# A change to a kernel

A Trainium2 kernel in raw Bass. Each change is traced through the code before it is run; then its result is given, and at the end why.

## The inputs

From the reference program:

~~~python
kernel_name = 'mk_sandwich_d1_jaxref_r8_5b6e8d'
~~~

The reference program's inputs, by name, type and shape:

~~~text
L0_attn_x: float32 [1, 2048, 128]
L0_attn_W_DQ: float32 [128, 32]
L0_attn_W_UQ: float32 [32, 128]
L0_attn_W_QR: float32 [32, 64]
L0_attn_W_DKV: float32 [128, 32]
L0_attn_W_UK: float32 [32, 128]
L0_attn_W_UV: float32 [32, 128]
L0_attn_W_KR: float32 [128, 4]
L0_attn_W_O: float32 [128, 128]
L0_ffn_w1_w: float32 [512, 128]
L0_ffn_w1_s: float32 [512]
L0_ffn_w2_w: float32 [512, 128]
L0_ffn_w2_s: float32 [512]
L0_ffn_h1_w: float32 [512, 512]
L0_ffn_h1_s: float32 [512]
L0_ffn_h2_w: float32 [512, 512]
L0_ffn_h2_s: float32 [512]
L0_ffn_w3_w: float32 [128, 512]
L0_ffn_w3_s: float32 [128]
~~~

## The kernel

This version passes the check below. Parts that the changes do not touch are left out, as marked.

~~~python
from contextlib import ExitStack
import numpy as np
import concourse.bass as bass
from concourse import mybir
F32 = mybir.dt.float32
F32R = mybir.dt.float32r
BF16 = mybir.dt.bfloat16
ALU = mybir.AluOpType
ACT = mybir.ActivationFunctionType
S = 2048
D = 128
H, DH, DR = 16, 8, 4
DQK = DH + DR
LAT = 32
HID = 512
MB = HID // 128
TILE = 512
NT = S // TILE
NB = TILE // 128
KB = S // 128
NQ = H // 4
PARTS = 3
# ... lines 23 to 32 left out
STEPS = steps()
NSTEP = len(STEPS)
LAST = [NB * (t + 1) * (t + 2) // 2 for t in range(NT)]
EDGE = 7
LAG = 2
# ... lines 38 to 46 stand in the diff
            return stack.enter_context(nc.sbuf_tensor(name, shape, dt))
        def sem(name):
            return ctx.enter_context(nc.semaphore(name))
        x_sb = sb("x_sb", [128, KB, D])
        attn = sb("attn", [128, KB, D])
        id_sb = sb("id_sb", [128, 128])
        wo_sb = sb("wo_sb", [128, D])
        sc_sb = sb("sc_sb", [128, 4 * MB + 1])
        w12h = sb("w12h", [128, 2, HID], F32R)
        w12l = sb("w12l", [128, 2, HID], F32R)
        h12h = sb("h12h", [128, 2, MB, HID], F32R)
        h12l = sb("h12l", [128, 2, MB, HID], F32R)
        w3h = sb("w3h", [128, MB, D], F32R)
        w3l = sb("w3l", [128, MB, D], F32R)
        stat = sb("stat", [128, LNB, NB, 6])
# ... lines 62 to 73 stand in the diff
        v_quad = sb("v_quad", [128, KB, 4, VW], stack=att)
# ... lines 75 to 89 stand in the diff
        tab = sb("tab", [128, NT, 2, TILE], stack=proj)
        c_sb = [sb(f"c{i}_sb", [128, TILE], F32R, stack=proj) for i in range(2)]
        proj.close()
# ... lines 93 to 116 stand in the diff
        id_in = sem("id_in")
        wd_in = sem("wd_in")
        up_in = sem("up_in")
        late_in = sem("late_in")
# ... lines 121 to 124 left out
        stats_done = sem("stats_done")
        stats_seen = sem("stats_seen")
# ... lines 127 to 133 stand in the diff
        down_done = sem("down_done")
        c_hi = sem("c_hi")
# ... lines 136 to 149 left out
        exp_done = sem("exp_done")
        clip_done = sem("clip_done")
        pv_done = sem("pv_done")
        acc_zero = sem("acc_zero")
        acc_out = sem("acc_out")
        accT_done = sem("accT_done")
        rcp_done = sem("rcp_done")
        attn_done = sem("attn_done")
        lo_step = sem("lo_step")
        flag_mm = sem("flag_mm")
        flag_ready = sem("flag_ready")
# ... lines 161 to 167 stand in the diff
        xTh_ready = sem("xTh_ready")
        xTl_ready = sem("xTl_ready")
# ... lines 170 to 200 stand in the diff
        def quads(eng, step, tail):
            for s in range(EDGE):
                step(0, s)
# ... lines 204 to 212 left out
        def _(sp):
# ... lines 214 to 231 left out
            def load_q(quad, t):
                src = qk_dram[t][0, bass.ds(quad, 1)].rearrange("o i d h n -> (o i d) (h n)")
                sp.dma_start(q_st[:, t, :], src.unsqueeze(1).to_broadcast([PARTS * DQK, PARTS, 4 * TILE])).then_inc(q_in[t], 16)
            def load_k(quad, t):
                for i in range(PARTS):
                    src = qk_dram[t][1, bass.ds(quad, 1)].rearrange("o j d h n -> (o d) j (h n)")
# ... lines 238 to 242 left out
            def store_part(t, n, i):
                sp.wait_ge((part0, part1, part2)[i][n], t + 1)
                if n < 2:
                    dst = qk_dram[t][n, :, i, 0:DH]
                else:
                    dst = qk_dram[t][:, :, i, DH:DQK].rearrange("x q d h n -> (x q) d h n")
# ... lines 249 to 255 left out
            sp.dma_start(w_raw[:, 0:2 * HID].rearrange("p (g m) -> p g m", g=2), w12.rearrange("g p m -> p g m")).then_inc(ffnw_in[0], 16)
            sp.dma_start(w_raw[:, 2 * HID:2 * HID + MB * D].rearrange("p (k m) -> p k m", k=MB),
                         w3.rearrange("(k p) m -> p k m", p=128)).then_inc(ffnw_in[0], 16)
            sp.wait_ge(ffnw_split, 4)
            sp.dma_start(w_raw[:, :].rearrange("p (g k m) -> p g k m", g=2, k=MB),
                         h12.rearrange("g (k p) m -> p g k m", p=128)).then_inc(ffnw_in[1], 16)
            with sp.Fori(0, NQ - 1) as q:
                for t in range(NT - 1):
                    sp.wait_ge(scores_done, q * (2 * NSTEP) + 2 * LAST[t])
                    load_q(q + 1, t)
                for c in range(NT):
# ... lines 267 to 277 stand in the diff
            pool.memset(neg_half[:], -0.5).then_inc(filled, 1)
            pool.memset(v_all[:], 1.0).then_inc(filled, 1)
            pool.memset(zeros[:], 0.0).then_inc(filled, 1)
            pool.memset(ones_col[:], 1.0).then_inc(filled, 1)
            pool.wait_ge(filled, 4)
            def inverse_root(nth, slot):
                pool.wait_ge(var_ready, nth + 1)
                pool.tensor_tensor(rstd[:, slot, :], var_eps[:, slot, :], neg_half[:], ALU.pow).then_inc(rstd_ready, 1)
# ... lines 286 to 311 left out
            pool.tensor_copy(w3h[:], raw3).then_inc(ffnw_split, 1)
            pool.wait_ge(ffnw_split, 2)
            pool.tensor_tensor(w12l[:], raw12, w12h[:].bitcast(F32), ALU.subtract).then_inc(ffnw_split, 1)
            pool.tensor_tensor(w3l[:], raw3, w3h[:].bitcast(F32), ALU.subtract).then_inc(ffnw_split, 1)
            pool.wait_ge(ffnw_in[1], 16)
            pool.tensor_copy(h12h[:], rawh).then_inc(ffnw_split, 1)
            pool.wait_ge(ffnw_split, 5)
            pool.tensor_tensor(h12l[:], rawh, h12h[:].bitcast(F32), ALU.subtract).then_inc(ffnw_split, 1)
            with pool.Fori(0, NQ - 1) as q:
# ... lines 321 to 343 stand in the diff
                if n == 0:
                    act.wait_ge(rope_done, t + 1)
                    act.activation(parts[2][t % 2][:, 0, :], rope[2][:], ACT.Copy).then_inc(part0[2], 1)
                else:
                    second_part(2, t)
            def second_part(n, t):
                act.wait_ge(resid0[n], t + 1)
                act.activation(parts[n][t % 2][:, 1, :], resid[n][t % 2][:], ACT.Copy).then_inc(part1[n], 1)
# ... lines 352 to 380 left out
            def exps(q, s):
                t, kb, c0 = STEPS[s]
                wait(act, pv_done, q * NSTEP + (s - PBUF + 1))
                for half in range(2):
                    h = 2 * s + half
                    act.wait_ge(scores_done, q * (2 * NSTEP) + (h + 1))
                    slot = 2 * SLOT[h]
# ... lines 388 to 442 stand in the diff
                for n in range(NB):
                    i = dve.bn_stats(stat[:, slot, n, :], src(n))
                i.then_inc(stats_done, 1)
                dve.wait_ge(stats_done, nth + 1)
                if not isinstance(nth, int):
                    dve.sem_inc(stats_seen, 1)
                for n in range(NB):
                    i = dve.bn_aggr(mv[:, slot, n, :], stat[:, slot, n, :])
                i.then_inc(mv_done, 1)
                dve.wait_ge(mv_done, nth + 1)
                dve.tensor_scalar(var_eps[:, slot, :], mv[:, slot, :, 1], EPS, None, ALU.add).then_inc(var_ready, 1)
            def apply_x(dst, src, nth, slot):
                dve.wait_ge(rstd_ready, nth + 1)
                for n in range(NB):
                    i = dve.tensor_scalar(dst(n), src(n), mv[:, slot, n, 0:1], rstd[:, slot, n:n + 1], ALU.subtract, ALU.mult)
                return i
# ... lines 459 to 470 left out
            def residual(n, t):
                dve.wait_ge(part0[n], t + 1)
                wait(dve, part2[n], t - 1)
                src = ps[:, (B_QC, B_KC)[n], :] if n < 2 else rope[2][:]
# ... lines 475 to 480 left out
            for t in range(NT):
# ... lines 482 to 492 left out
                wait(dve, rope_done, t)
                dve.tensor_tensor(rope[0][:], ps[:, B_RA, :], tab[:, t, 0, :], ALU.mult)
                dve.tensor_tensor(rope[1][:], ps[:, B_RB, :], tab[:, t, 1, :], ALU.mult).then_inc(rope_mul, 1)
# ... lines 496 to 499 left out
            residual(2, NT - 1)
            dve.wait_ge(v_copied, NT)
# ... lines 502 to 507 stand in the diff
                p = p_sb[:, s % PBUF, 2 * half:2 * half + 2, :]
                if kb < NB * t:
# ... lines 510 to 517 left out
            def evacuate(q, t):
                dve.wait_ge(pv_done, q * NSTEP + LAST[t])
                wait(dve, accT_done, q * NT + t)
                dve.tensor_copy(acc_sb[:], ps[:, B_ACC + t % 2, :]).then_inc(acc_out, 1)
            def normalise(q, t):
                dve.wait_ge(accT_done, q * NT + (t + 1))
                bank = ps[:, B_ACC + t % 2, :].rearrange("p (n h v) -> p n h v", n=NB, h=4)
                dve.reciprocal(rcp[:], bank[:, :, :, DH]).then_inc(rcp_done, 1)
# ... lines 526 to 546 stand in the diff
                if s == 5 and not prev:
                    normalise(q - 1, NT - 1)
                if t > 0 and kb == 2:
                    evacuate(q, t - 1)
                if t > 0 and kb == 6:
# ... lines 552 to 624 stand in the diff
                for n in range(NB):
                    i = pe.transpose(ps[:, bank, n * 128:(n + 1) * 128], src(n), id_sb[:])
                return i
            def turn_x(t):
                pe.wait_ge(xn_ready, t + 1)
                wait(pe, xnT_ready, t)
# ... lines 631 to 659 left out
            def scores(q, h):
                s, half = h // 2, h % 2
                t, kb, c0 = STEPS[s]
                if kb == 0 and half == 0:
                    pe.wait_ge(q_in[t], (q + 1) * 16)
                if kb == NB * t and half == 0:
                    pe.wait_ge(k_in[t], (q + 1) * (16 * PARTS))
                wait(pe, exp_done, q * (2 * NSTEP) + SLOT_USED[h])
                for j in range(2):
                    head = (2 * half + j) * TILE
                    key = head + (kb % NB) * 128
                    i = pe.matmul(ps[:, 2 * SLOT[h] + j, c0:], k_st[:, kb // NB, key:key + 128],
                                  q_st[:, t, head + c0:head + TILE], start=True, stop=True)
# ... lines 673 to 678 stand in the diff
                if kb == 0:
                    wait(pe, attn_done, q * NT + (t - 1))
                for j in range(4):
                    i = pe.matmul(ps[32 * j:32 * j + VW, B_ACC + t % 2, c0:], v_quad[:, kb, j, :], p_sb[:, s % PBUF, j, c0:],
                                  start=(kb == 0), stop=(kb == NB * (t + 1) - 1))
                i.then_inc(pv_done, 1)
# ... lines 685 to 690 stand in the diff
                scores(q, 2 * s + 1)
                if s >= LAG:
# ... lines 693 to 695 left out
                t, kb, _ = STEPS[s]
                if s == 5 and not first:
# ... lines 698 to 776 stand in the diff
    import concourse.bacc as bacc
    from concourse.bass_utils import run_bass_kernel_spmd
    a = np.asarray
    content = np.arange(H * DH).reshape(NQ, 4, DH).transpose(0, 2, 1).reshape(-1)
    rope = np.arange(H * DR).reshape(NQ, 4, DR).transpose(0, 2, 1).reshape(-1)
# ... lines 782 to 788 left out
    arrays = {
# ... lines 790 to 792 left out
        "table": np.stack([np.tile(cos[dim], (2, 1)), np.tile(sin[dim], (2, 1))]).astype(np.float32),
# ... lines 794 to 799 left out
"scales": np.concatenate([a(v).reshape(-1, 128) for v in (L0_ffn_w1_s, L0_ffn_w2_s, L0_ffn_h1_s, L0_ffn_h2_s, L0_ffn_w3_s)]).T,
    }
    nc = bacc.Bacc("TRN2", target_bir_lowering=False, num_devices=1)
    ins, args = {}, {}
    for name, v in arrays.items():
        v = np.ascontiguousarray(v)
        ins["in_" + name] = v
        args[name] = nc.dram_tensor("in_" + name, v.shape, F32, kind="ExternalInput").ap()
    args["out"] = nc.dram_tensor("out", (1, S, D), F32, kind="ExternalOutput").ap()
# ... lines 809 to 811 left out
~~~

## The check

Each version is built for the chip and then run in the instruction-level simulator with its race detector on. The run must end, and the outputs must be finite and agree with the reference within bounds. A version can fail by a data race, a semaphore race, a deadlock, NaN or inf, wrong values, a read of memory that it has not written, or a refusal by the build. The simulator fills memory that was never written with NaN and refuses most reads of bytes that still belong to an earlier tile. The race detector takes semaphore waits and drains, with what follows from them, as order. Queue order serves between TensorE's matmuls and transposes, except in the row-tile case below; on another engine it does not order a compute instruction's write after an earlier compute instruction's read, whatever the distance. It also counts as data races, when nothing orders them, two engines on one PSUM bank and 32-partition quadrant, reads included; two matmuls from different row tiles of one tiling mode into one bank and quadrant; and two Pool instructions in which different Q7 cores both read or both write the same 16 partitions, the cores being counted from each operand's start partition. A wait on an engine's compute instruction covers its earlier compute instructions. Most reads of SBUF or PSUM bytes last written under another tensor's name are refused, padding included.

## Change 1, to the kernel above

~~~diff
--- before.py
+++ after.py
@@ -38,9 +38,27 @@
 SLOT = [h % SLOTS for h in range(2 * NSTEP)]
 SLOT_USED = [max(u for u in range(h - 2 * NSTEP, h) if SLOT[u % (2 * NSTEP)] == SLOT[h]) + 1 for h in range(2 * NSTEP)]
 LNB = 4
-LN2_ORDER = [("att", 0), ("att", 1), ("ffn", 0), ("ffn", 1), ("att", 2), ("att", 3), ("ffn", 2), ("ffn", 3)]
+LN2_ORDER = [("att", 0), ("ffn", 0), ("att", 1), ("att", 2), ("ffn", 1), ("ffn", 2), ("att", 3), ("ffn", 3)]
 LN2_NTH = {what: NT + n for n, what in enumerate(LN2_ORDER)}
 LN2_SLOT = {what: (NT + n) % LNB for n, what in enumerate(LN2_ORDER)}
+FFN_PLAN = [("h1", 1, 0), ("h1", 2, 0), ("h1", 3, 0), ("gate", 0, 1), ("up", 0, 1), ("h2", 0, 0), ("gate", 1, 1), ("up", 1, 1),
+            ("h2", 1, 0), ("gate", 2, 1), ("up", 2, 1), ("h2", 2, 0), ("h2", 3, 0), ("gate", 3, 1), ("up", 3, 1),
+            ("down", 0, 0), ("h1", 0, 1)]
+FF_BANKS = 6
+def ffn_counts():
+    signals = {"mm": ("gate", "up", "h1", "h2", "down"), "act": ("gate", "h1", "h2", "down"), "dve": ("gate", "up"),
+               "low": ("h1", "h2"), "u": ("up",)}
+    at, total = {}, {}
+    for kind, tiles in (("first", (1,)), ("mid", (0, 1)), ("last", (0,))):
+        for name, stages in signals.items():
+            n = 0
+            for pos, (stage, m, tile) in enumerate(FFN_PLAN):
+                if tile in tiles:
+                    n += stage in stages
+                    at[kind, name, pos] = n
+            total[kind, name] = n
+    return at, total
+AT, TOTAL = ffn_counts()
 def build(nc, x, wdown, wup, table, ident, mask, wo, w12, h12, w3, scales, out):
     with ExitStack() as ctx:
         def sb(name, shape, dt=F32, stack=ctx):
@@ -62,12 +80,27 @@
         mv = sb("mv", [128, LNB, NB, 2])
         var_eps = sb("var_eps", [128, LNB, NB])
         rstd = sb("rstd", [128, LNB, NB])
-        nb = sb("nb", [128, LNB, NB])
         neg_half = sb("neg_half", [128, NB])
         lo_max = sb("lo_max", [128, 6])
         lo_any = sb("lo_any", [128, 1])
         ones_col = sb("ones_col", [128, 1])
         lo_flag = sb("lo_flag", [1, 1])
+        half_sc = sb("half_sc", [128, 2, MB])
+        split = ExitStack()
+        parts = [[sb(f"part{n}{b}", [128, PARTS, TILE], BF16, stack=split) for b in range(2)] for n in range(3)]
+        resid = [[sb(f"resid{n}{b}", [128, TILE], stack=split) for b in range(2)] for n in range(3)]
+        rope = [sb(f"rope{i}", [128, TILE], stack=split) for i in range(3)]
+        split.close()
+        x1 = sb("x1", [128, KB, D])
+        yb = sb("yb", [128, 2, NB, D])
+        attnT = sb("attnT", [128, TILE])
+        xn2 = sb("xn2", [128, 2, NB, D])
+        xTh = sb("xTh", [128, S], F32R)
+        xTl = sb("xTl", [128, S], F32R)
+        y_sb = sb("y_sb", [128, TILE])
+        acc_sb = sb("acc_sb", [128, TILE])
+        rcp = sb("rcp", [128, NB, 4])
+        o_y = sb("o_y", [128, NB, D])
         att = ExitStack()
         w_raw = sb("w_raw", [128, 2 * MB * HID], stack=att)
         v_all = sb("v_all", [128, KB, NQ, 4 * VW], stack=att)
@@ -75,15 +108,10 @@
         k_st = sb("k_st", [ROWS, NT, 4 * TILE], BF16, stack=att)
         q_st = sb("q_st", [ROWS, NT, 4 * TILE], BF16, stack=att)
         msk = sb("msk", [128, 128], stack=att)
-        acc_sb = sb("acc_sb", [128, TILE], stack=att)
-        rcp = sb("rcp", [128, NB, 4], stack=att)
         zeros = sb("zeros", [128, NB * 4 * VW], stack=att)
         wd_sb = sb("wd_sb", [128, 3 * 128], stack=att)
         up_raw = sb("up_raw", [128, 512], stack=att)
         up_sb = sb("up_sb", [128, 512], F32R, stack=att)
-        parts = [[sb(f"part{n}{b}", [128, PARTS, TILE], BF16, stack=att) for b in range(2)] for n in range(3)]
-        resid = [[sb(f"resid{n}{b}", [128, TILE], stack=att) for b in range(2)] for n in range(3)]
-        rope = [sb(f"rope{i}", [128, TILE], stack=att) for i in range(3)]
         proj = ExitStack()
         xn = sb("xn", [128, KB, D], stack=proj)
         xnT = sb("xnT", [128, 2, TILE], stack=proj)
@@ -93,24 +121,18 @@
         p_sb = sb("p_sb", [128, PBUF, 4, TILE], stack=att)
         att.close()
         ffn = ExitStack()
-        x1 = sb("x1", [128, KB, D], stack=ffn)
-        yb = sb("yb", [128, 2, NB, D], stack=ffn)
-        attnT = sb("attnT", [128, 2, TILE], stack=ffn)
-        xn2 = sb("xn2", [128, 2, NB, D], stack=ffn)
-        xTh = sb("xTh", [128, S], F32R, stack=ffn)
-        xTl = sb("xTl", [128, S], F32R, stack=ffn)
-        g_h = [[sb(f"g{i}{j}h", [128, MB, TILE], F32R, stack=ffn) for j in range(2)] for i in range(2)]
-        g_l = [[sb(f"g{i}{j}l", [128, MB, TILE], F32R, stack=ffn) for j in range(2)] for i in range(2)]
-        g_f = [sb(f"gf{i}", [128, TILE], stack=ffn) for i in range(3)]
-        s_f = [sb(f"sf{i}", [128, TILE], stack=ffn) for i in range(2)]
+        g_h = [sb(f"g{i}h", [128, MB, TILE], F32R, stack=ffn) for i in range(3)]
+        g_l = [sb(f"g{i}l", [128, MB, TILE], F32R, stack=ffn) for i in range(3)]
+        g_f = [sb(f"gf{i}", [128, TILE], stack=ffn) for i in range(4)]
+        t_f = [sb(f"tf{i}", [128, TILE], stack=ffn) for i in range(2)]
+        r_f = [sb(f"rf{i}", [128, TILE], stack=ffn) for i in range(2)]
         u_f = [sb(f"uf{i}", [128, TILE], stack=ffn) for i in range(2)]
-        y_sb = [sb(f"y_sb{i}", [128, TILE], stack=ffn) for i in range(2)]
         ffn.close()
         ps = ctx.enter_context(nc.psum_tensor("ps", [128, 8, TILE], F32))
         B_TR, B_C, B_RA, B_RB, B_QC, B_KC, B_V = 0, 1, 3, 4, 5, 6, 7
         B_ACC = 6
-        B_AT, B_WO, B_T2 = 0, 2, 6
-        FF_BANKS, B_YT = 6, 6
+        B_MID = [7, 6, 6, 6]
+        B_FLAG, B_XT, B_YT = 7, 6, 7
         qk_dram = [nc.dram_tensor(f"qk_parts{t}", [2, NQ, PARTS, DQK, 4, TILE], BF16).ap() for t in range(NT)]
         x_in = [sem(f"x_in{t}") for t in range(NT)]
         tab_in = [sem(f"tab_in{t}") for t in range(NT)]
@@ -127,7 +149,7 @@
         mv_done = sem("mv_done")
         var_ready = sem("var_ready")
         rstd_ready = sem("rstd_ready")
-        nb_ready = sem("nb_ready")
+        scales_ready = sem("scales_ready")
         xn_ready = sem("xn_ready")
         tr_done = sem("tr_done")
         xnT_ready = sem("xnT_ready")
@@ -161,7 +183,9 @@
         at_done = sem("at_done")
         attnT_ready = sem("attnT_ready")
         wo_done = sem("wo_done")
-        yb_ready = sem("yb_ready")
+        y_copied = sem("y_copied")
+        ln_sub = sem("ln_sub")
+        ln_mul = sem("ln_mul")
         x1_ready = sem("x1_ready")
         xn2_ready = sem("xn2_ready")
         t2_done = sem("t2_done")
@@ -170,31 +194,39 @@
         ff_mm = sem("ff_mm")
         ff_act = sem("ff_act")
         ff_dve = sem("ff_dve")
-        gh_ready = sem("gh_ready")
-        g_ready = sem("g_ready")
+        g_low = sem("g_low")
+        u_low = sem("u_low")
         uh_ready = sem("uh_ready")
         yT_done = sem("yT_done")
         o_ready = sem("o_ready")
+        oy_copied = sem("oy_copied")
         o_out = sem("o_out")
         block = ctx.enter_context(nc.Block())
         DOWNS, UPS = 4, 5
         OUTS = 3 * PARTS
         FILLS = 6
-        plan = [("up", a, m, g) for a in range(2) for m in range(MB) for g in range(2)]
-        plan += [("h1", a, m, 0) for a in range(2) for m in range(MB)]
-        plan += [("h2", a, m, 0) for a in range(2) for m in range(MB)]
-        plan += [("down", a, 0, 0) for a in range(2)]
-        reader = []
-        count = {"act": 0, "dve": 0}
-        for stage, a, m, g in plan:
-            e = "dve" if (stage, g) == ("up", 1) else "act"
-            count[e] += 1
-            reader.append((e, count[e]))
-        N_MM, N_ACT, N_DVE = len(plan), count["act"], count["dve"]
-        N_G = 3 * 2 * MB
-        N_GH = 2 * 2 * MB
-        def g_count(stage, a, m):
-            return {"up": 0, "h1": 2 * MB, "h2": 4 * MB}[stage] + a * MB + m + 1
+        def ffn_tiles(eng, segment):
+            segment(-1, "first", None)
+            segment(0, "mid", "first")
+            with eng.Fori(1, NT - 1) as t:
+                segment(t, "mid", "mid")
+            segment(NT - 1, "last", "mid")
+        def products(kind):
+            return [(pos, stage, m) for pos, (stage, m, _) in enumerate(FFN_PLAN) if (kind, "mm", pos) in AT]
+        def base(name, t):
+            return 0 if isinstance(t, int) and t < 0 else t * TOTAL["mid", name] + TOTAL["first", name]
+        def done(name, t, kind, prev, pos, before=False):
+            if not before:
+                return base(name, t) + AT[kind, name, pos] if (kind, name, pos) in AT else None
+            if prev is None or (prev, name, pos) not in AT:
+                return None
+            return base(name, t) - (TOTAL[prev, name] - AT[prev, name, pos])
+        def gelu_buffer(pos):
+            return [p for p, (stage, _, _) in enumerate(FFN_PLAN) if stage in ("h1", "h2")].index(pos) % len(g_f)
+        def earlier(stages, pos, step, n_all):
+            order = [p for p, (stage, _, _) in enumerate(FFN_PLAN) if stage in stages]
+            i = order.index(pos) - step
+            return order[i % n_all], i < 0
         def wait(eng, semaphore, value):
             if not isinstance(value, int) or value > 0:
                 eng.wait_ge(semaphore, value)
@@ -267,11 +299,14 @@
                     sp.wait_ge(scores_done, q * (2 * NSTEP) + 2 * (LAST[NT - 2] + NB * (c + 1)))
                     load_k(q + 1, c)
                 load_q(q + 1, NT - 1)
-            with sp.Fori(0, NT // 2) as u:
-                for a in range(2):
-                    sp.wait_ge(o_ready, u * 2 + a + 3)
-                    sp.dma_start(out.rearrange("o (n p) d -> p (o n) d", p=128)[:, bass.ds((u * 2 + a) * NB, NB), :],
-                                 x1[:, bass.ds((u * 2 + a) * NB, NB), :]).then_inc(o_out, 16)
+            out_t = out.rearrange("o (n p) d -> p (o n) d", p=128)
+            def store(t):
+                sp.dma_start(out_t[:, bass.ds(t * NB, NB), :], x1[:, bass.ds(t * NB, NB), :]).then_inc(o_out, 16)
+            with sp.Fori(0, NT - 1) as t:
+                sp.wait_ge(o_ready, t + 1)
+                store(t)
+            sp.wait_ge(o_ready, NT)
+            store(NT - 1)
             sp.wait_ge(o_out, 16 * NT)
         @block.gpsimd
         def _(pool):
@@ -321,23 +356,45 @@
                 for c in range(NT):
                     pool.wait_ge(pv_done, q * NSTEP + (LAST[NT - 2] + NB * (c + 1)))
                     v_stage(q + 1, c).then_inc(v_in, 1)
-            def add_x1(t):
-                pool.wait_ge(yb_ready, t + 1)
-                pool.tensor_tensor(x1[:, NB * t:NB * (t + 1), :], x_sb[:, NB * t:NB * (t + 1), :], yb[:, t % 2, :, :], ALU.add).then_inc(x1_ready, 1)
-            for nth, what in enumerate(LN2_ORDER):
-                stage, t = what
-                if (stage, t % 2) == ("ffn", 0):
-                    add_x1(t)
-                    add_x1(t + 1)
-                inverse_root(NT + nth, (NT + nth) % LNB)
-            pool.sem_inc(o_ready, 2)
-            with pool.Fori(0, NT // 2) as u:
-                for a in range(2):
-                    tile = u * 2 + a
-                    inverse_root(3 * NT + tile, a)
-                    pool.wait_ge(yb_ready, NT + tile + 1)
-                    o = x1[:, bass.ds(tile * NB, NB), :]
-                    pool.tensor_tensor(o, o, yb[:, a, :, :], ALU.add).then_inc(o_ready, 1)
+            def normalised_add(dst, res, src, y, slot, nth, ready):
+                pool.tensor_tensor(y, src, mv[:, slot, :, 0:1].to_broadcast([128, NB, D]), ALU.subtract).then_inc(ln_sub, 1)
+                pool.wait_ge(ln_sub, nth + 1)
+                pool.tensor_tensor(y, y, rstd[:, slot, :].unsqueeze(2).to_broadcast([128, NB, D]), ALU.mult).then_inc(ln_mul, 1)
+                pool.wait_ge(ln_mul, nth + 1)
+                pool.tensor_tensor(dst, res, y, ALU.add).then_inc(ready, 1)
+            def root(what):
+                inverse_root(LN2_NTH[what], LN2_SLOT[what])
+            def make_x1(t):
+                y, blocks = yb[:, t % 2, :, :], slice(NB * t, NB * (t + 1))
+                pool.wait_ge(rstd_ready, LN2_NTH["att", t] + 1)
+                normalised_add(x1[:, blocks, :], x_sb[:, blocks, :], y, y, LN2_SLOT["att", t], t, x1_ready)
+            root(("att", 0))
+            make_x1(0)
+            root(("ffn", 0))
+            root(("att", 1))
+            make_x1(1)
+            root(("att", 2))
+            root(("ffn", 1))
+            make_x1(2)
+            def gpsimd_segment(t, kind, prev):
+                for pos, stage, m in products(kind):
+                    if stage == "up":
+                        pool.wait_ge(uh_ready, done("u", t, kind, prev, pos))
+                        pool.tensor_tensor(g_l[0][:, m, :], u_f[m % 2][:], g_h[0][:, m, :].bitcast(F32), ALU.subtract).then_inc(u_low, 1)
+                        if isinstance(t, int) and t == 0 and m == 1:
+                            root(("ffn", 3))
+                if kind == "first":
+                    root(("ffn", 2))
+                    root(("att", 3))
+                    make_x1(3)
+                else:
+                    inverse_root(3 * NT + t, 0)
+                if kind == "mid":
+                    pool.wait_ge(rstd_ready, t + (3 * NT + 1))
+                    pool.wait_ge(oy_copied, t + 1)
+                    o = x1[:, bass.ds(t * NB, NB), :]
+                    normalised_add(o, o, o_y[:], o_y[:], 0, t + NT, o_ready)
+            ffn_tiles(pool, gpsimd_segment)
         @block.scalar
         def _(act):
             def rope_part(n, t):
@@ -388,55 +445,33 @@
                     act.activation(p_sb[:, s % PBUF, 2 * half:2 * half + 2, c0:], ps[:, slot:slot + 2, c0:],
                                    ACT.Exp, scale=SCALE).then_inc(exp_done, 1)
             quads(act, exps, lambda: None)
-            def copy_attnT(t):
-                act.wait_ge(at_done, t + 1)
-                wait(act, wo_done, t - 1)
-                act.activation(attnT[:, t % 2, :], ps[:, B_AT + t % 2, :], ACT.Copy).then_inc(attnT_ready, 1)
-            def apply_ln(dst, src, slot):
-                for n in range(NB):
-                    i = act.activation(dst[:, n, :], src[:, n * D:(n + 1) * D], ACT.Identity, bias=nb[:, slot, n:n + 1], scale=rstd[:, slot, n:n + 1])
-                return i
-            def normalise_attn(t):
-                act.wait_ge(nb_ready, t + 1)
-                wait(act, x1_ready, t - 1)
-                apply_ln(yb[:, t % 2], ps[:, B_WO + t, :], LN2_SLOT["att", t]).then_inc(yb_ready, 1)
-            def ffn_input_hi(t):
-                act.wait_ge(t2_done, t + 1)
-                act.activation(xTh[:, t * TILE:(t + 1) * TILE], ps[:, B_T2 + t % 2, :], ACT.Copy).then_inc(xTh_ready, 1)
-            for t in range(NT):
-                copy_attnT(t)
-            for t in (0, 2):
-                normalise_attn(t)
-                normalise_attn(t + 1)
-                ffn_input_hi(t)
-                ffn_input_hi(t + 1)
-            act.sem_inc(ff_act, 1)
-            act.wait_ge(late_in, 48)
-            with act.Fori(0, NT // 2) as u:
-                n_s = n_g = 0
-                for o, (stage, a, m, g) in enumerate(plan):
-                    bank = o % FF_BANKS
-                    if (stage, g) == ("up", 1):
+            act.wait_ge(scales_ready, 1)
+            def scalar_segment(t, kind, prev):
+                for pos, stage, m in products(kind):
+                    if stage == "up":
                         continue
-                    act.wait_ge(ff_mm, u * N_MM + (o + 1))
-                    if stage == "up":
-                        act.wait_ge(ff_dve, u * N_DVE + (1 + max(0, n_s - 1)))
-                        act.activation(s_f[n_s % 2][:], ps[:, bank, :], ACT.Silu, scale=sc_sb[:, m:m + 1]).then_inc(ff_act, 1)
-                        n_s += 1
+                    act.wait_ge(ff_mm, done("mm", t, kind, prev, pos))
+                    bank = ps[:, pos % FF_BANKS, :]
+                    if stage == "gate":
+                        other, before = earlier(("gate",), pos, 2, MB)
+                        used = done("dve", t, kind, prev, other, before)
+                        if used is not None:
+                            act.wait_ge(ff_dve, used)
+                        act.activation(t_f[m % 2][:], bank, ACT.Tanh, scale=half_sc[:, 0, m:m + 1]).then_inc(ff_act, 1)
                     elif stage == "down":
-                        act.activation(y_sb[a][:], ps[:, bank, :], ACT.Copy, scale=sc_sb[:, 4 * MB:4 * MB + 1]).then_inc(ff_act, 1)
+                        if not isinstance(t, int) or t > 0:
+                            act.wait_ge(yT_done, t)
+                        act.activation(y_sb[:], bank, ACT.Copy, scale=sc_sb[:, 4 * MB:4 * MB + 1]).then_inc(ff_act, 1)
                     else:
-                        k = {"h1": 2, "h2": 3}[stage]
-                        gen = {"h1": 1, "h2": 0}[stage]
-                        act.wait_ge(g_ready, u * N_G + (2 * MB + max(0, n_g - 2)))
-                        act.activation(g_f[n_g % 3][:], ps[:, bank, :], ACT.Gelu, scale=sc_sb[:, k * MB + m:k * MB + m + 1])
-                        act.activation(g_h[gen][a][:, m, :], ps[:, bank, :], ACT.Gelu, scale=sc_sb[:, k * MB + m:k * MB + m + 1]).then_inc(ff_act, 1)
-                        n_g += 1
-                for a in range(2):
-                    tile = u * 2 + a
-                    act.wait_ge(nb_ready, NT + tile + 1)
-                    act.wait_ge(o_ready, u * 2 + (a + 1))
-                    apply_ln(yb[:, a], ps[:, B_YT + a, :], a).then_inc(yb_ready, 1)
+                        k, gen = {"h1": (2, 1), "h2": (3, 2)}[stage]
+                        other, before = earlier(("h1", "h2"), pos, len(g_f), 2 * MB)
+                        used = done("low", t, kind, prev, other, before)
+                        if used is not None:
+                            act.wait_ge(g_low, used)
+                        scale = sc_sb[:, k * MB + m:k * MB + m + 1]
+                        act.activation(g_f[gelu_buffer(pos)][:], bank, ACT.Gelu, scale=scale)
+                        act.activation(g_h[gen][:, m, :], bank, ACT.Gelu, scale=scale).then_inc(ff_act, 1)
+            ffn_tiles(act, scalar_segment)
         @block.vector
         def _(dve):
             def stats(src, nth, slot):
@@ -502,6 +537,8 @@
             dve.wait_ge(resid0[1], NT)
             dve.memset(ps[:, B_ACC:B_ACC + 2, :], 0.0).then_inc(acc_zero, 1)
             dve.wait_ge(late_in, 48)
+            dve.tensor_scalar(half_sc[:, 0, :], sc_sb[:, 0:MB], 0.5, None, ALU.mult)
+            dve.scalar_tensor_tensor(half_sc[:, 1, :], sc_sb[:, 0:MB], 0.5, sc_sb[:, MB:2 * MB], ALU.mult, ALU.mult).then_inc(scales_ready, 1)
             def clip(q, s, half):
                 t, kb, c0 = STEPS[s]
                 dve.wait_ge(exp_done, q * (2 * NSTEP) + (2 * s + half + 1))
@@ -526,21 +563,54 @@
                 dve.wait_ge(rcp_done, q * NT + (t + 1))
                 dst = attn[:, NB * t:NB * (t + 1), bass.ds(q * (4 * DH), 4 * DH)].rearrange("p n (h v) -> p n h v", h=4)
                 dve.tensor_tensor(dst, bank[:, :, :, 0:DH], rcp[:].unsqueeze(3).to_broadcast([128, NB, 4, DH]), ALU.mult).then_inc(attn_done, 1)
-            def lo_of_weights():
+            def largest_lo(n):
                 dve.wait_ge(ffnw_split, 6)
                 pieces = [w12l[:, 0, :], w12l[:, 1, :], w3l[:].rearrange("p k m -> p (k m)")]
                 pieces += [h12l[:, g, :, :].rearrange("p k m -> p (k m)") for g in range(2)]
-                for n, w in enumerate(pieces):
-                    i = dve.tensor_reduce(lo_max[:, n:n + 1], w.bitcast(F32), mybir.AxisListType.X, ALU.max, apply_absolute_value=True)
-                i.then_inc(lo_step, 1)
-                dve.wait_ge(lo_step, 1)
+                dve.tensor_reduce(lo_max[:, n:n + 1], pieces[n].bitcast(F32), mybir.AxisListType.X, ALU.max,
+                                  apply_absolute_value=True).then_inc(lo_step, 1)
+            def any_lo():
+                dve.wait_ge(lo_step, 5)
                 dve.tensor_reduce(lo_max[:, 5:6], lo_max[:, 0:5], mybir.AxisListType.X, ALU.max).then_inc(lo_step, 1)
-                dve.wait_ge(lo_step, 2)
+                dve.wait_ge(lo_step, 6)
                 dve.tensor_scalar(lo_any[:], lo_max[:, 5:6], 0.0, None, ALU.is_gt).then_inc(lo_step, 1)
+            def copy_attnT(t):
+                dve.wait_ge(at_done, t + 1)
+                wait(dve, wo_done, t)
+                dve.tensor_copy(attnT[:], ps[:, B_MID[t], :]).then_inc(attnT_ready, 1)
+            def take_y(t):
+                dve.wait_ge(wo_done, t + 1)
+                wait(dve, x1_ready, t - 1)
+                dve.tensor_copy(yb[:, t % 2, :, :].rearrange("p n d -> p (n d)"), ps[:, B_MID[t], :]).then_inc(y_copied, 1)
+                dve.wait_ge(y_copied, t + 1)
+                stats(lambda n: yb[:, t % 2, n, :], LN2_NTH["att", t], LN2_SLOT["att", t])
+            def stats_ffn(t):
+                dve.wait_ge(x1_ready, t + 1)
+                stats(lambda n: x1[:, t * NB + n, :], LN2_NTH["ffn", t], LN2_SLOT["ffn", t])
+            def norm_ffn(t):
+                wait(dve, t2_done, t - 1)
+                apply_x(lambda n: xn2[:, t % 2, n, :], lambda n: x1[:, t * NB + n, :], LN2_NTH["ffn", t], LN2_SLOT["ffn", t]).then_inc(xn2_ready, 1)
+            def ffn_input(t):
+                cols = slice(t * TILE, (t + 1) * TILE)
+                dve.wait_ge(t2_done, t + 1)
+                dve.tensor_copy(xTh[:, cols], ps[:, B_XT, :]).then_inc(xTh_ready, 1)
+                dve.wait_ge(xTh_ready, t + 1)
+                dve.tensor_tensor(xTl[:, cols], ps[:, B_XT, :], xTh[:, cols].bitcast(F32), ALU.subtract).then_inc(xTl_ready, 1)
+            def copy_flag():
+                dve.wait_ge(flag_mm, 1)
+                dve.tensor_copy(lo_flag[:], ps[0:1, B_FLAG, 0:1]).then_inc(flag_ready, 1)
+            vector_extra = {(1, 3 + n): [(largest_lo, n)] for n in range(5)}
+            vector_extra.update({
+                (2, 0): [(any_lo,)], (2, 7): [(copy_flag,)], (2, 8): [(copy_attnT, 0)], (2, 10): [(take_y, 0)],
+                (3, 0): [(stats_ffn, 0)], (3, 1): [(norm_ffn, 0)], (3, 8): [(ffn_input, 0)], (3, 9): [(copy_attnT, 1)],
+                (3, 11): [(take_y, 1)], (3, 12): [(copy_attnT, 2)], (3, 14): [(take_y, 2)], (3, 15): [(stats_ffn, 1)]})
             def vector_step(q, s):
                 t, kb, c0 = STEPS[s]
                 for half in range(2):
                     clip(q, s, half)
+                if isinstance(q, int) and q == NQ - 1:
+                    for what, *args in vector_extra.get((t, kb), []):
+                        what(*args)
                 prev = isinstance(q, int) and q == 0
                 if s == 2 and not prev:
                     evacuate(q - 1, NT - 1)
@@ -552,73 +622,47 @@
                     normalise(q, t - 1)
             def vector_tail():
                 evacuate(NQ - 1, NT - 1)
-                normalise(NQ - 1, NT - 1)
             quads(dve, vector_step, vector_tail)
-            def minus_mean(nth, slot):
-                dve.wait_ge(rstd_ready, nth + 1)
-                dve.scalar_tensor_tensor(nb[:, slot, :], mv[:, slot, :, 0], -1.0, rstd[:, slot, :], ALU.mult, ALU.mult).then_inc(nb_ready, 1)
-            def stats_att(t):
-                dve.wait_ge(wo_done, t + 1)
-                stats(lambda n: ps[:, B_WO + t, n * D:(n + 1) * D], LN2_NTH["att", t], LN2_SLOT["att", t])
-            def stats_ffn(t):
-                dve.wait_ge(x1_ready, t + 1)
-                stats(lambda n: x1[:, t * NB + n, :], LN2_NTH["ffn", t], LN2_SLOT["ffn", t])
-            def norm_ffn(t):
-                wait(dve, t2_done, t - 1)
-                apply_x(lambda n: xn2[:, t % 2, n, :], lambda n: x1[:, t * NB + n, :], LN2_NTH["ffn", t], LN2_SLOT["ffn", t]).then_inc(xn2_ready, 1)
-            def ffn_input_lo(t):
-                dve.wait_ge(xTh_ready, t + 1)
-                cols = slice(t * TILE, (t + 1) * TILE)
-                dve.tensor_tensor(xTl[:, cols], ps[:, B_T2 + t % 2, :], xTh[:, cols].bitcast(F32), ALU.subtract).then_inc(xTl_ready, 1)
-            stats_att(0)
-            stats_att(1)
-            minus_mean(LN2_NTH["att", 0], LN2_SLOT["att", 0])
-            minus_mean(LN2_NTH["att", 1], LN2_SLOT["att", 1])
-            stats_ffn(0)
-            stats_ffn(1)
-            lo_of_weights()
-            norm_ffn(0)
-            norm_ffn(1)
-            stats_att(2)
-            stats_att(3)
-            ffn_input_lo(0)
-            ffn_input_lo(1)
-            minus_mean(LN2_NTH["att", 2], LN2_SLOT["att", 2])
-            minus_mean(LN2_NTH["att", 3], LN2_SLOT["att", 3])
-            stats_ffn(2)
-            stats_ffn(3)
-            norm_ffn(2)
-            norm_ffn(3)
-            ffn_input_lo(2)
-            ffn_input_lo(3)
-            dve.wait_ge(flag_mm, 1)
-            dve.tensor_copy(lo_flag[:], ps[0:1, B_AT, 0:1]).then_inc(flag_ready, 1)
-            dve.sem_inc(ff_dve, 1)
-            with dve.Fori(0, NT // 2) as u:
-                n_g = n_u = 0
-                for o, (stage, a, m, g) in enumerate(plan):
-                    bank = o % FF_BANKS
-                    if (stage, g) == ("up", 1):
-                        full = u_f[n_u % 2]
-                        dve.wait_ge(ff_mm, u * N_MM + (o + 1))
-                        dve.wait_ge(ff_act, u * N_ACT + (1 + reader[o - 1][1]))
-                        dve.scalar_tensor_tensor(full[:], ps[:, bank, :], sc_sb[:, MB + m:MB + m + 1], s_f[n_u % 2][:],
-                                                 ALU.mult, ALU.mult).then_inc(ff_dve, 1)
-                        n_u += 1
-                        dve.wait_ge(ff_dve, u * N_DVE + (1 + n_u))
-                        dve.tensor_copy(g_h[0][a][:, m, :], full[:]).then_inc(uh_ready, 1)
-                        dve.wait_ge(uh_ready, u * N_DVE + n_u)
-                        dve.tensor_tensor(g_l[0][a][:, m, :], full[:], g_h[0][a][:, m, :].bitcast(F32), ALU.subtract).then_inc(g_ready, 1)
+            between = {
+                (-1, 4): [(norm_ffn, 1)], (-1, 7): [(normalise, NQ - 1, NT - 1), (ffn_input, 1)], (-1, 10): [(copy_attnT, 3)],
+                (-1, 16): [(stats_ffn, 2), (norm_ffn, 2), (take_y, 3)],
+                (0, 1): [(ffn_input, 2)], (0, 7): [(stats_ffn, 3)], (0, 10): [(norm_ffn, 3)], (0, 16): [(ffn_input, 3)]}
+            def vector_segment(t, kind, prev):
+                for pos, stage, m in products(kind):
+                    bank = ps[:, pos % FF_BANKS, :]
+                    if stage == "gate":
+                        dve.wait_ge(ff_act, done("act", t, kind, prev, pos))
+                        dve.scalar_tensor_tensor(r_f[m % 2][:], t_f[m % 2][:], 1.0, bank, ALU.add, ALU.mult).then_inc(ff_dve, 1)
+                    elif stage == "up":
+                        dve.wait_ge(ff_mm, done("mm", t, kind, prev, pos))
+                        dve.wait_ge(ff_dve, done("dve", t, kind, prev, pos - 1))
+                        other, before = earlier(("up",), pos, 2, MB)
+                        used = done("u", t, kind, prev, other, before)
+                        if used is not None:
+                            dve.wait_ge(u_low, used)
+                        dve.scalar_tensor_tensor(u_f[m % 2][:], bank, half_sc[:, 1, m:m + 1], r_f[m % 2][:], ALU.mult, ALU.mult).then_inc(ff_dve, 1)
+                        dve.wait_ge(ff_dve, done("dve", t, kind, prev, pos))
+                        dve.tensor_copy(g_h[0][:, m, :], u_f[m % 2][:]).then_inc(uh_ready, 1)
                     elif stage in ("h1", "h2"):
-                        gen = {"h1": 1, "h2": 0}[stage]
-                        dve.wait_ge(ff_act, u * N_ACT + (1 + reader[o][1]))
-                        dve.tensor_tensor(g_l[gen][a][:, m, :], g_f[n_g % 3][:], g_h[gen][a][:, m, :].bitcast(F32), ALU.subtract).then_inc(g_ready, 1)
-                        n_g += 1
-                    elif stage == "down":
-                        tile = u * 2 + a
-                        dve.wait_ge(yT_done, tile + 1)
-                        stats(lambda n: ps[:, B_YT + a, n * D:(n + 1) * D], 3 * NT + tile, a)
-                        minus_mean(3 * NT + tile, a)
+                        gen = {"h1": 1, "h2": 2}[stage]
+                        dve.wait_ge(ff_act, done("act", t, kind, prev, pos))
+                        dve.tensor_tensor(g_l[gen][:, m, :], g_f[gelu_buffer(pos)][:], g_h[gen][:, m, :].bitcast(F32),
+                                          ALU.subtract).then_inc(g_low, 1)
+                    if isinstance(t, int):
+                        for what, *args in between.get((t, pos), []):
+                            what(*args)
+                if kind != "first":
+                    dve.wait_ge(yT_done, t + 1)
+                    if not isinstance(t, int) or t > 0:
+                        dve.wait_ge(o_ready, t)
+                    if kind == "mid":
+                        dve.tensor_copy(o_y[:].rearrange("p n d -> p (n d)"), ps[:, B_YT, :]).then_inc(oy_copied, 1)
+                    stats(lambda n: ps[:, B_YT, n * D:(n + 1) * D], t + 3 * NT, 0)
+            ffn_tiles(dve, vector_segment)
+            last = slice(NB * (NT - 1), NB * NT)
+            apply_x(lambda n: o_y[:, n, :], lambda n: ps[:, B_YT, n * D:(n + 1) * D], 4 * NT - 1, 0).then_inc(ln_mul, 1)
+            dve.wait_ge(ln_mul, 2 * NT)
+            dve.tensor_tensor(x1[:, last, :], x1[:, last, :], o_y[:], ALU.add).then_inc(o_ready, 1)
         @block.tensor
         def _(pe):
             def transpose4(bank, src):
@@ -673,6 +717,8 @@
                 i.then_inc(scores_done, 1)
             def weigh(q, s):
                 t, kb, c0 = STEPS[s]
+                if isinstance(q, int) and q == 0 and s == 0:
+                    pe.wait_ge(acc_zero, 1)
                 pe.wait_ge(clip_done, q * (2 * NSTEP) + (2 * s + 2))
                 if kb == NB * t:
                     pe.wait_ge(v_in, q * NT + (t + 1))
@@ -685,6 +731,32 @@
             def turn(q, t):
                 pe.wait_ge(acc_out, q * NT + (t + 1))
                 transpose4(B_ACC + t % 2, lambda n: acc_sb[:, n * 128:(n + 1) * 128]).then_inc(accT_done, 1)
+            def turn_attn(t):
+                pe.wait_ge(attn_done, (NQ - 1) * NT + t + 1)
+                if B_MID[t] == B_FLAG:
+                    pe.wait_ge(flag_ready, 1)
+                transpose4(B_MID[t], lambda n: attn[:, t * NB + n, :]).then_inc(at_done, 1)
+            def project(t):
+                pe.wait_ge(late_in, 48)
+                pe.wait_ge(attnT_ready, t + 1)
+                for n in range(NB):
+                    i = pe.matmul(ps[:, B_MID[t], n * D:(n + 1) * D], attnT[:, n * 128:(n + 1) * 128], wo_sb[:], start=True, stop=True)
+                i.then_inc(wo_done, 1)
+            def turn_x1(t, bank_free):
+                pe.wait_ge(*bank_free)
+                pe.wait_ge(xn2_ready, t + 1)
+                transpose4(B_XT, lambda n: xn2[:, t % 2, n, :]).then_inc(t2_done, 1)
+            def flag_sum():
+                pe.wait_ge(lo_step, 7)
+                pe.wait_ge(attn_done, (NQ - 1) * NT + 2)
+                pe.matmul(ps[0:1, B_FLAG, 0:1], lo_any[:], ones_col[:], start=True, stop=True).then_inc(flag_mm, 1)
+            def then(semaphore, value, what, *args):
+                pe.wait_ge(semaphore, value)
+                what(*args)
+            tensor_extra = {
+                (2, 7): [(flag_sum,)], (2, 8): [(turn_attn, 0)], (2, 10): [(project, 0)],
+                (3, 8): [(turn_x1, 0, (attn_done, (NQ - 1) * NT + 3))], (3, 9): [(then, xTl_ready, 1, turn_attn, 1)], (3, 11): [(project, 1)],
+                (3, 12): [(then, y_copied, 2, turn_attn, 2)], (3, 14): [(project, 2)]}
             def tensor_step(q, s):
                 first = isinstance(q, int) and q == 0
                 scores(q, 2 * s)
@@ -698,79 +770,78 @@
                     turn(q - 1, NT - 1)
                 if t > 0 and kb == 5:
                     turn(q, t - 1)
+                if isinstance(q, int) and q == NQ - 1:
+                    for what, *args in tensor_extra.get((t, kb), []):
+                        what(*args)
             def tensor_tail():
                 for s in range(NSTEP - LAG, NSTEP):
                     weigh(NQ - 1, s)
-                turn(NQ - 1, NT - 1)
             pe.wait_ge(xnT_ready, NT)
             pe.wait_ge(c_lo, 2 * NT)
             pe.wait_ge(rope_mul, NT)
             pe.wait_ge(resid0[0], NT)
-            pe.wait_ge(acc_zero, 1)
             quads(pe, tensor_step, tensor_tail)
-            pe.wait_ge(attn_done, NQ * NT)
-            for t in range(NT):
-                wait(pe, attnT_ready, t - 1)
-                transpose4(B_AT + t % 2, lambda n: attn[:, t * NB + n, :]).then_inc(at_done, 1)
-                if t == 0:
-                    pe.wait_ge(late_in, 48)
-                pe.wait_ge(attnT_ready, t + 1)
-                for n in range(NB):
-                    i = pe.matmul(ps[:, B_WO + t, n * D:(n + 1) * D], attnT[:, t % 2, n * 128:(n + 1) * 128], wo_sb[:], start=True, stop=True)
-                i.then_inc(wo_done, 1)
-            pe.wait_ge(lo_step, 3)
-            pe.matmul(ps[0:1, B_AT, 0:1], lo_any[:], ones_col[:], start=True, stop=True).then_inc(flag_mm, 1)
-            for t in range(NT):
-                pe.wait_ge(xn2_ready, t + 1)
-                wait(pe, xTl_ready, t - 1)
-                transpose4(B_T2 + t % 2, lambda n: xn2[:, t % 2, n, :]).then_inc(t2_done, 1)
             def product(bank, terms, with_lo):
                 n, last = 0, (4 if with_lo else 2) * len(terms) - 1
                 for ready, wh, wl, ah, al in terms:
                     if ready is not None:
-                        pe.wait_ge(g_ready, ready)
+                        pe.wait_ge(*ready)
                     for w, v in ((wh, ah), (wh, al), (wl, ah), (wl, al))[:4 if with_lo else 2]:
                         i = pe.matmul(ps[:, bank, :], w, v, start=(n == 0), stop=(n == last))
                         n += 1
                 i.then_inc(ff_mm, 1)
-            def ffn_pairs(with_lo):
-                with pe.Fori(0, NT // 2) as u:
-                    for o, (stage, a, m, g) in enumerate(plan):
-                        bank = o % FF_BANKS
-                        if o < FF_BANKS:
-                            pe.wait_ge(ff_act, u * N_ACT + 1)
-                            pe.wait_ge(ff_dve, u * N_DVE + 1)
+            between = {
+                (-1, 7): [(turn, NQ - 1, NT - 1), (turn_x1, 1, (y_copied, 3))], (-1, 10): [(then, xTl_ready, 2, turn_attn, 3)],
+                (-1, 16): [(project, 3)], (0, 0): [(turn_x1, 2, (y_copied, 4))], (0, 16): [(turn_x1, 3, (xTl_ready, 3))]}
+            def tensor_segment(with_lo):
+                def segment(t, kind, prev):
+                    for pos, stage, m in products(kind):
+                        bank = pos % FF_BANKS
+                        here = [p for p, _, _ in products(kind) if p < pos and p % FF_BANKS == bank]
+                        there = [p for p, _, _ in products(prev) if p % FF_BANKS == bank]
+                        if here or there:
+                            p = (here or there)[-1]
+                            name = "dve" if FFN_PLAN[p][0] in ("gate", "up") else "act"
+                            pe.wait_ge({"dve": ff_dve, "act": ff_act}[name], done(name, t, kind, prev, p, not here))
                         else:
-                            engine, n = reader[o - FF_BANKS]
-                            if engine == "act":
-                                pe.wait_ge(ff_act, u * N_ACT + (1 + n))
-                            else:
-                                pe.wait_ge(ff_dve, u * N_DVE + (1 + n))
+                            used = [h for h in range(2 * NSTEP) if SLOT[h] == bank // 2][-1]
+                            pe.wait_ge(exp_done, (NQ - 1) * (2 * NSTEP) + (used + 1))
                         cols = slice(m * 128, (m + 1) * 128)
-                        if stage == "up":
-                            tok = bass.ds((u * 2 + a) * TILE, TILE)
+                        low = base("low", t)
+                        if stage in ("gate", "up"):
+                            g = ("gate", "up").index(stage)
+                            tok = bass.ds((t + 1) * TILE, TILE)
+                            pe.wait_ge(xTl_ready, t + 2)
                             terms = [(None, w12h[:, g, cols], w12l[:, g, cols], xTh[:, tok], xTl[:, tok])]
                         elif stage == "h1":
-                            terms = [(u * N_G + g_count("up", a, k), h12h[:, 0, k, cols], h12l[:, 0, k, cols],
-                                      g_h[0][a][:, k, :], g_l[0][a][:, k, :]) for k in range(MB)]
+                            terms = [((u_low, base("u", t) + (k + 1)) if m == 0 else None, h12h[:, 0, k, cols], h12l[:, 0, k, cols],
+                                      g_h[0][:, k, :], g_l[0][:, k, :]) for k in range(MB)]
                         elif stage == "h2":
-                            terms = [(u * N_G + g_count("h1", a, k), h12h[:, 1, k, cols], h12l[:, 1, k, cols],
-                                      g_h[1][a][:, k, :], g_l[1][a][:, k, :]) for k in range(MB)]
+                            terms = [((g_low, low + k) if m == 0 else None, h12h[:, 1, k, cols], h12l[:, 1, k, cols],
+                                      g_h[1][:, k, :], g_l[1][:, k, :]) for k in range(MB)]
                         else:
-                            terms = [(u * N_G + g_count("h2", a, k), w3h[:, k, :], w3l[:, k, :],
-                                      g_h[0][a][:, k, :], g_l[0][a][:, k, :]) for k in range(MB)]
+                            h2 = [p for p, (s, _, _) in enumerate(FFN_PLAN) if s == "h2"]
+                            terms = [((g_low, low + AT[kind, "low", h2[k]]), w3h[:, k, :], w3l[:, k, :],
+                                      g_h[2][:, k, :], g_l[2][:, k, :]) for k in range(MB)]
                         product(bank, terms, with_lo)
-                    for a in range(2):
-                        pe.wait_ge(ff_act, u * N_ACT + (1 + reader[N_MM - 2 + a][1]))
-                        pe.wait_ge(yb_ready, NT + u * 2)
-                        transpose4(B_YT + a, lambda n: y_sb[a][:, n * 128:(n + 1) * 128]).then_inc(yT_done, 1)
+                        if isinstance(t, int):
+                            for what, *args in between.get((t, pos), []):
+                                what(*args)
+                    if kind != "first":
+                        down = FFN_PLAN.index(("down", 0, 0))
+                        pe.wait_ge(ff_act, done("act", t, kind, prev, down))
+                        if isinstance(t, int) and t == 0:
+                            pe.wait_ge(attn_done, NQ * NT)
+                        else:
+                            pe.wait_ge(mv_done, 3 * NT + t)
+                        transpose4(B_YT, lambda n: y_sb[:, n * 128:(n + 1) * 128]).then_inc(yT_done, 1)
+                return segment
             pe.wait_ge(flag_ready, 1)
-            pe.wait_ge(xTl_ready, NT)
             flag = pe.value_load(lo_flag[0:1, 0:1].bitcast(mybir.dt.int32))
             with pe.If(flag != 0):
-                ffn_pairs(True)
+                ffn_tiles(pe, tensor_segment(True))
             with pe.Else():
-                ffn_pairs(False)
+                ffn_tiles(pe, tensor_segment(False))
 def kernel(L0_attn_x, L0_attn_W_DQ, L0_attn_W_UQ, L0_attn_W_QR, L0_attn_W_DKV, L0_attn_W_UK, L0_attn_W_UV,
            L0_attn_W_KR, L0_attn_W_O, L0_ffn_w1_w, L0_ffn_w1_s, L0_ffn_w2_w, L0_ffn_w2_s, L0_ffn_h1_w, L0_ffn_h1_s,
            L0_ffn_h2_w, L0_ffn_h2_s, L0_ffn_w3_w, L0_ffn_w3_s):
~~~

### Trace

1. Hunks in order.
   - `LN2_ORDER` is reordered. `FFN_PLAN` (17 products) and its count tables are new.
   - `nb` is dropped and `half_sc` added. `parts`, `resid`, `rope` move to a closed stack `split`; x1, yb, attnT, xn2, xTh, xTl, y_sb, acc_sb, rcp, o_y are allocated after its close.
   - `g_h`/`g_l` become three generations. t_f, r_f and u_f replace s_f.
   - `B_MID = [7, 6, 6, 6]`, flag bank 7, XT bank 6, YT bank 7.
   - Some semaphores are replaced, and `ln_sub`, `ln_mul` and `oy_copied` are new.
   - SP stores per tile. Pool does the LN subtract, multiply and add.
   - ACT uses Tanh in place of Silu.
   - DVE and PE place tail work inside the last quad and run `ffn_tiles`.
   - `acc_zero` moves into `weigh`.

2. Does the overlay collide with live data? `split` holds 18432 + 12288 + 6144 = 36864 bytes. The new names through y_sb total 8192+4096+2048+4096+8192+8192+2048 = 36864, so acc_sb starts exactly past `rope`. acc_sb, used in every quad, therefore shares nothing with the projection buffers. x1, yb and attnT are first written in the last quad, after PE consumed the q/k loads that come from the stored parts. SBUF growth is about 2 KiB; the total cannot be formed, since `PBUF` is in left-out lines.

3. The ffn stack lies over w_raw, v_all, v_quad, k_st, q_st and the start of p_sb. Can a g, t, r or u write come too early? Every such write follows a wait on `ff_mm` or a chain from it. The first such product follows `tensor_tail` on PE, whose matmuls complete in program order by the Trainium skill's TensorE page. w_raw's Pool readers end before `ffnw_split` 6, which DVE waits for in `largest_lo`. Closed.

4. Do LN counts match execution order? The numbers are att0=4, ffn0=5, att1=6, att2=7, ffn1=8, ffn2=9, att3=10, ffn3=11. DVE runs take_y(0) at (2,10), stats_ffn(0) at (3,0), take_y(1), take_y(2), stats_ffn(1) at (3,15), then at (-1,16) stats_ffn(2) and take_y(3), then stats_ffn(3) at (0,7), then 12 at the end of segment 0. Pool's roots run 4,5,6,7,8, then 9,10 in "first", 11 in segment 0, then 12. The orders agree.

5. Slot reuse in mv and rstd. Slot 0 (att0) is overwritten by ffn1 after `x1_ready` 2. Slot 1 (ffn0) is overwritten by ffn2 after DVE saw `t2_done` 1. Slot 2 waits `x1_ready` 2 in take_y(3), slot 3 waits `x1_ready` 4. For numbers 13 to 15, `dve.wait_ge(o_ready, t)` covers Pool's reads.

6. Bank 7 in the last quad. flag_sum at (2,7) waits attn_done 14, after normalise of tile 1. turn_attn(0) waits flag_ready. project(0) waits attnT_ready 1. Does the t=3 accumulation overwrite y before take_y(0) reads it? `weigh` at kb 0 waits only attn_done 14, but also `clip_done` of step (3,0), a DVE instruction behind take_y(0) at (2,10). That wait covers the copy. Closed.

7. Bank 6. turn_x1(0) at (3,8) waits attn_done 15. turn_attn(1) waits xTl_ready 1, turn_attn(2) y_copied 2, turn_x1(1) y_copied 3, turn_attn(3) xTl_ready 2, turn_x1(2) y_copied 4, turn_x1(3) xTl_ready 3. Each waits for the last DVE read. For YT in bank 7, t=0 waits attn_done 16, later t waits mv_done 12+t, which is the previous tile's stats.

8. Can the interleaving deadlock? At (-1,7) PE turns the last accumulator after `acc_out` 16 from vector_tail; DVE normalises after its own pos 7. At (-1,10) turn_attn(3) needs attn_done 16 and xTl_ready 2, both from DVE at (-1,7). At (-1,16) stats_ffn(2) needs x1_ready 3, which needs roots 7 and 8, both available after (3,15). norm_ffn(2) needs root 9, which Pool reaches after the four ups. take_y(3) needs project(3), which follows copy_attnT(3). Pool's root(ffn3) after up 1 of segment 0 needs stats_ffn(3) at (0,7), which needs make_x1(3) from the first segment. No cycle.

9. Keys below `EDGE`: would an extra be skipped because q is not an int there? The earliest is (1,3), which is s = 4+3 = 7 = EDGE. The loop's shape is partly left out; s at or above EDGE fits the printed head.

10. FFN banks. In "first", positions 3,4,6,7,14 wait exp_done; 9,10,13,16 wait on an earlier position. In mid 0, pos 0 (bank 0) waits pos 6's ff_dve; pos 5 (bank 5) has no earlier user and waits exp_done. Mid to mid: banks 0..5 wait on 12,13,14,15,16,11. In last, pos 15 waits the previous down. `done(..., before)` at t=0, low, pos 16 gives 1-(1-1) = 1. Correct.

11. Operand waits. h1 m=0 at pos 16 waits `u_low` base+1..4; m=1..3 run later on the same PE. h2 at pos 5 waits g_low low+0..3: k=0 was made at pos 16 of the previous segment, k=1..3 at pos 0,1,2. down waits the h2 counts. Overwrites: g_h[0] at pos 4 follows h1 at 0..2 by ff_mm; g_h[1] m=0 at pos 16 follows h2 at 12; g_h[2] follows down. u_f waits u_low two ups back; t_f waits ff_dve; g_f waits g_low four back; y_sb waits yT_done t. DVE's read-after-write through r_f and u_f has `ff_dve` waits.

12. Arithmetic. r = (tanh(g·s1/2)+1)·g and u = up·(0.5·s1·s2)·r equals silu(g·s1)·up·s2. half_sc reaches ACT by scales_ready, and DVE by the ff_act chain. Pool touches only SBUF; the DVE operations take one PSUM tensor input each.

13. Tail. ln_mul gets 4+3 Pool increments and one DVE increment; DVE's comes after `o_ready` 3, so no wait can be met by the wrong one. `lo_step` reaches 5, 6, 7 in order. o_ready's fourth increment is also after the third. Fori(1, NT-1) covers 1 and 2, as Fori(0, NQ-1) excludes its end.

14. Moving acc_zero: scores use banks 0 to 5, whose projection readers are still waited for; the first write into banks 6 and 7 is weigh(0,0)'s, into bank 6, and it waits. Stale rows in those banks stay finite.

15. No fault is found. The riskiest new access is the t=3 accumulation into bank 7 after y of tile 0, closed by `pe.wait_ge(clip_done, ...)`. Some doubt remains on space and left-out lines. The forecast is a pass.

Verdict before the run: it passes the check (chance of passing: 80 in 100).

### Result

The version passed the check.

## Why change 1 passed

A near version failed with a data race:

~~~text
RaceCondition: Single-core race (core 0)
WRITE(rf0) without proper synchronization with prior op READ(acc_sb) which is PE instruction #1442, but this WRITE is only synchronized with PE instructions through #1435.
Prior Instruction I-4741 :  PE Matmult wait:S[acc_out]>=16 out=[dt.float32@ps_set+3584:[[4096, 128], [1, 128]]] in=[dt.float32@id_sb_set:[[128, 128], [1, 128]], dt.float32@acc_sb_set:[[512, 128], [1, 128]]] start_tensor_calc=True stop_tensor_calc=True is_transpose=True tile_size=(128, 128) tile_position=(0, 0) 
[cut]
~~~

From that version to this one:

~~~diff
--- before.py
+++ after.py
@@ -99,4 +99,6 @@
         xTl = sb("xTl", [128, S], F32R)
         y_sb = sb("y_sb", [128, TILE])
+        acc_sb = sb("acc_sb", [128, TILE])
+        rcp = sb("rcp", [128, NB, 4])
         o_y = sb("o_y", [128, NB, D])
         att = ExitStack()
@@ -107,6 +109,4 @@
         q_st = sb("q_st", [ROWS, NT, 4 * TILE], BF16, stack=att)
         msk = sb("msk", [128, 128], stack=att)
-        acc_sb = sb("acc_sb", [128, TILE], stack=att)
-        rcp = sb("rcp", [128, NB, 4], stack=att)
         zeros = sb("zeros", [128, NB * 4 * VW], stack=att)
         wd_sb = sb("wd_sb", [128, 3 * 128], stack=att)
~~~

The easiest place to break is the start of the FFN, which now overlaps the last quad. `r_f` lives on the `ffn` stack, over the closed `att` stack, and the gate writes it with `dve.scalar_tensor_tensor(r_f[m % 2][:], t_f[m % 2][:], 1.0, bank, ...)` after waiting only for `ff_act`. That reaches PE as far as the gate's own product, at position 3 of the first segment.

PE's last accumulator turn, however, comes later: `(-1, 7): [(turn, NQ - 1, NT - 1), ...]`. It reads `acc_sb` after the gate's product.

In the near version `acc_sb` was allocated with `stack=att`, so `rf0` lay over it. The message says so: the WRITE of `rf0` against a READ of `acc_sb` by a PE transpose waiting `S[acc_out]>=16`, which is PE #1442, with the write ordered only through #1435. Which gate wrote is not printed; likely the first one, m = 0.

Here `acc_sb = sb("acc_sb", [128, TILE])` and `rcp` stand on the outer context, before `att = ExitStack()`, so no `ffn` buffer covers them. The rule comes from the message and the check: a compute instruction's write over another tensor's bytes needs a wait or an explicit drain that covers another engine's earlier read. The old kernel kept both on `att` safely because `turn(NQ - 1, NT - 1)` stood in `tensor_tail` and `normalise(NQ - 1, NT - 1)` in `vector_tail`, and PE then waited with `pe.wait_ge(attn_done, NQ * NT)` before every FFN product.

On a chip. No chip run of this version is shown, and a pass in the simulator leaves that open.

The trace in hindsight. The forecast was right. Step 2 came nearest, with "acc_sb starts exactly past `rope`", but it tested only the overlay with the projection buffers. Step 3 is incomplete: its list of what lies under `ffn` leaves out `msk`, `zeros`, `wd_sb`, `up_raw` and `up_sb`, which are allocated between `q_st` and `p_sb`, and it never says that `acc_sb`, read after the first FFN products, had to lie clear of the `ffn` buffers. Step 8 placed that turn at (-1,7) and tested only deadlock.

Step 10 holds, its list 'In "first", positions 3,4,6,7,14 wait exp_done' included. Position 9 has bank 3, which position 3 used, and 10 has bank 4, so those do wait on earlier ones; but 14 has bank 2 and no earlier user, and 13 (bank 1) follows 7, 16 (bank 4) follows 10, so the list stands.

Step 1 names `u_f` among the buffers that replace `s_f`, but the old kernel already had `u_f`. Step 9 rested on left-out lines. The pass settles the space doubt.

To carry over. When work that closed one phase is moved in among the first instructions of the next, list each buffer it still reads and check that no buffer of the next phase is laid over it.
